# A change to a kernel

A Trainium2 kernel in raw Bass. Each change is traced through the code before it is run; then its result is given, and at the end why.

## The inputs

From the reference program:

~~~python
kernel_name = 'mk_seq_preln_d2_jaxref_r8_0fda52'
~~~

The reference program's inputs, by name, type and shape:

~~~text
L0_attn_x: float32 [2, 1024, 128]
L0_attn_norm_attn_w: float32 [128]
L0_attn_Wq: float32 [128, 128]
L0_attn_Wk: float32 [128, 32]
L0_attn_Wv: float32 [128, 32]
L0_attn_Wo: float32 [128, 128]
L0_attn_qn_w: float32 [8]
L0_attn_kn_w: float32 [8]
L0_attn_ssm_norm_w: float32 [128]
L0_attn_Wx: float32 [128, 320]
L0_attn_Wdt: float32 [64, 128]
L0_attn_bdt: float32 [128]
L0_attn_A_log: float32 [128, 128]
L0_attn_Dp: float32 [128]
L0_attn_Wsel: float32 [128, 128]
L0_attn_bsel: float32 [128]
L0_attn_sel_gate: float32 [128]
L0_attn_Wimp: float32 [128, 128]
L0_attn_bimp: float32 [128]
L0_attn_Wg: float32 [128, 128]
L0_attn_bg: float32 [128]
L0_attn_Wout: float32 [128, 128]
L0_attn_norm_ffn_w: float32 [128]
L0_attn_W1: float32 [128, 1024]
L0_attn_W2: float32 [512, 128]
L0_ffn_scores: float32 [512, 8]
L0_ffn_expert_weights: float32 [512, 2]
L0_ffn_expert_indices: int32 [512, 2]
L0_ffn_w1: float32 [8, 128, 512]
L0_ffn_w2: float32 [8, 512, 128]
L0_ffn_bias: float32 [128]
L1_attn_W_dq: float32 [32, 128]
L1_attn_W_uq: float32 [128, 32]
L1_attn_W_dkv: float32 [32, 128]
L1_attn_W_uk: float32 [128, 32]
L1_attn_W_uv: float32 [128, 32]
L1_attn_W_o: float32 [128, 128]
L1_ffn_w_r1: float32 [128, 32]
L1_ffn_b_r1: float32 [32]
L1_ffn_w_r2: float32 [32, 8]
L1_ffn_b_r2: float32 [8]
L1_ffn_w_h1: float32 [128, 32]
L1_ffn_b_h1: float32 [32]
L1_ffn_w_h2: float32 [32, 1]
L1_ffn_b_h2: float32 [1]
L1_ffn_expert_w1: float32 [8, 256, 64]
L1_ffn_expert_b1: float32 [8, 64]
L1_ffn_expert_w2: float32 [8, 64, 384]
L1_ffn_expert_b2: float32 [8, 384]
L1_ffn_w_s1: float32 [256, 64]
L1_ffn_b_s1: float32 [64]
L1_ffn_w_s2: float32 [64, 384]
L1_ffn_b_s2: float32 [384]
L1_ffn_shared_weight: float32 []
L1_ffn_w_f1: float32 [128, 256]
L1_ffn_b_f1: float32 [256]
L1_ffn_w_f2: float32 [256, 128]
L1_ffn_b_f2: float32 [128]
L1_ffn_integration_weight: float32 [128]
L1_ffn_mu: float32 [128]
~~~

## The kernel

This version passes the check below. Parts that the changes do not touch are left out, as marked.

~~~python
import numpy as np
import concourse.bass as bass
from concourse import mybir
from contextlib import ExitStack, contextmanager
F32 = mybir.dt.float32
BF16 = mybir.dt.bfloat16
I32 = mybir.dt.int32
ALU = mybir.AluOpType
ACT = mybir.ActivationFunctionType
AX = mybir.AxisListType
D = 128
BATCH, SEQ = 2, 1024
T = BATCH * SEQ
BLK = 512
# ... lines 15 to 42 left out
class Core:
    def __init__(self, nc, ctx):
        self.nc, self.ctx = nc, ctx
        self.sem_ctx, self.sems, self.stale = ctx, [], []
        pairs = [ctx.enter_context(nc.psum_tensor(f"banks{2 * i}_{2 * i + 1}", [128, 2, BLK], F32)) for i in range(4)]
        self.pair = [p[:, :, :] for p in pairs]
        self.bank = [pairs[i // 2][:, i % 2, :] for i in range(8)]
        self.warm = self.sb("warm", [1, 1])
        self.mats = self.sb("mats", [128, MTOT])
        self.cols = self.sb("cols", [128, len(COLS)])
        self.x = self.sb("x", [128, T])
        self.hn = self.sb("hn", [128, T])
    def sb(self, name, shape, dt=F32, ctx=None):
        return (ctx or self.ctx).enter_context(self.nc.sbuf_tensor(name, shape, dt))
    def sem(self, name):
        s = self.sem_ctx.enter_context(self.nc.semaphore(name))
        self.sems.append(s)
        return s
# ... lines 61 to 63 left out
        ctx = ExitStack()
# ... lines 65 to 73 left out
        for ctx, _ in self.stale:
# ... lines 75 to 80 left out
    def m(self, name, rows=128, lo=0, n=None):
        o = MOFF[name] + lo
        return self.mats[0:rows, o:o + (MATS[name] - lo if n is None else n)]
    def m_at(self, name, rows, cols=None):
        o = MOFF[name]
        cols = cols or slice(0, MATS[name])
        return self.mats[rows, o + cols.start:o + cols.stop]
    def c(self, name, rows=128):
        return self.c_at(name, slice(0, rows))
# ... lines 90 to 101 left out
def sl(i, w=BLK):
    return slice(i * w, (i + 1) * w)
Q_ORDER = [0, 0, 0, 1, 1, 1, 2, 2, 2]
K_ORDER = [0, 1, 2] * 3
def attention(k, tag, q_lin, k_lin, k_heads, v, causal, attn_t, front, units, tok=None, residual=False,
# ... lines 107 to 119 left out
    with ExitStack() as ctx:
# ... lines 121 to 164 left out
        for place in range(2 * NE):
# ... lines 166 to 197 left out
        normed = k.sem(f"{tag}_normed")
# ... lines 199 to 207 left out
        front.mparts_ready = mparts_ready
# ... lines 209 to 213 left out
        with nc.Block() as block:
            @block.sync
            def _(sp):
# ... lines 217 to 220 left out
                def load_part(i, p):
                    g, b = units[i]
                    if i == first_of[b]:
                        sp.wait_ge(front.sent[b][p], 32)
# ... lines 225 to 290 left out
            def _(pe):
# ... lines 292 to 309 left out
                def turn_max(i, half):
                    pe.wait_ge(mparts_ready[half], i + 1)
                    if i > 0:
                        pe.wait_ge(normed, 2 * i - 1 + (half if not causal else 0))
# ... lines 314 to 356 left out
                def turn_out(i, qb):
                    pe.wait_ge(osb_ready, 2 * i + qb + 1)
                    pe.wait_ge(normed, 2 * i + qb)
# ... lines 360 to 414 left out
                pe.wait_ge(normed, 16)
# ... lines 416 to 423 left out
            def _(act):
                def rows(i, half):
# ... lines 426 to 428 left out
                    nc.scalar.copy(mrow[:, half, :], turned[0:12, :]).then_inc(mrow_ready[half], 1)
                def out_copy(i, qb):
                    act.wait_ge(pv_done, NE * i + half_end[qb] + 1)
                    act.wait_ge(oturned, 2 * i + qb)
                    nc.scalar.copy(osb[:, :], out_acc[:, :]).then_inc(osb_ready, 1)
# ... lines 434 to 452 left out
                def stage(i):
# ... lines 454 to 458 left out
                    if i == first_of[b]:
                        front.v_wait(act, b)
                    heads = slice(g, g + 1) if shared else slice(4 * g, 4 * g + 4)
                    nc.scalar.copy(vst[i % 2][:, :, :, 0:HD], v[:, b * QT:(b + 1) * QT, heads, :]).then_inc(vstaged, 1)
# ... lines 463 to 470 left out
                for n in range(NBLK if not residual else 0):
                    act.wait_ge(final_turned, n + 1)
                    nc.scalar.copy(attn_t[:, sl(n)], k.bank[n % 2][:, :]).then_inc(final_copied, 1)
            @block.vector
            def _(dve):
# ... lines 476 to 501 left out
                def out_norm(i, qb):
                    dve.wait_ge(oturned, 2 * i + qb + 1)
                    dve.wait_ge(normed, 2 * i + qb)
# ... lines 505 to 509 left out
                    nc.vector.tensor_tensor(dst, tv[:, :, :, 0:8],
                                            rden[:, :, :].unsqueeze(3).to_broadcast([128, 4, 4, 8]), ALU.mult)\
                        .then_inc(normed, 1)
# ... lines 513 to 525 left out
                front.vector_first(dve)
                dve.wait_ge(const_ready, CONSTS)
                for n in range(own_from):
                    take_max(0, n)
                    front.vector_second(dve, n)
# ... lines 531 to 533 left out
                    body(i)
                out_norm(UNITS - 1, 1)
                for n in range(NBLK if residual else 0):
# ... lines 537 to 548 stand in the diff
        self.wc = k.sb("wc", [128, 320], ctx=ctx)
        self.wkt = k.sb("wkt", [32, 128], ctx=ctx)
# ... lines 551 to 556 stand in the diff
        self.rs_tok = k.sb("rs_tok", [128, NT], ctx=ctx)
        self.qparts = [scan.xparts[:, i, :] for i in range(3)]
        self.kparts = [scan.xparts[:, 3, sl(i)] for i in range(3)]
        self.stage = [k.sb(f"made_ahead{i}", [128, SEQ // TILE, TILE], ctx=ctx) for i in range(2)]
# ... lines 561 to 573 stand in the diff
        self.k_made = k.sem("front_k_made")
        self.sqk_ready = k.sem("front_sqk_ready")
        self.rot_made = k.sem("front_rot_made")
# ... lines 577 to 594 left out
        self.kept = scan.kept
        self.scan_in = k.sem("front_scan_in")
        self.part_ready = [[k.sem(f"front_part_ready{h}{p}") for p in range(3)] for h in range(2)]
        self.sent = [[k.sem(f"front_sent{h}{p}") for p in range(3)] for h in range(2)]
    def send(self, sp, h, p):
        sp.wait_ge(self.part_ready[h][p], 2)
        sp.dma_start(self.d["q_lin"][p][:, sl(h, SEQ)], self.qparts[p][:, sl(h, SEQ)]).then_inc(self.sent[h][p], 16)
        sp.wait_ge(self.part_ready[h][p], 3)
# ... lines 603 to 610 stand in the diff
        self.send(sp, 0, 2)
        load_part(0, 1)
        load_part(0, 2)
# ... lines 614 to 616 left out
    def sync_third(self, sp):
        sp.wait_ge(self.unit_ready, 6)
        sp.dma_start(self.scan.ct[:, :], self.d["ct_kept"]).then_inc(self.scan_in, 16)
        sp.dma_start(self.scan.bt[:, :], self.d["bt_kept"]).then_inc(self.scan_in, 16)
        for p in range(3):
            for g in range(4):
                sp.dma_start(self.scan.xparts[32 * p:32 * p + 32, g, :], self.d["xparts_kept"][p, sl(g, 32), :])\
# ... lines 624 to 627 left out
    def gpsimd_third(self, pool):
        nc, scan = self.k.nc, self.scan
# ... lines 630 to 632 left out
        for b in range(2):
            for jj in range(D // 16):
                for m in AHEAD_UNITS:
# ... lines 636 to 638 left out
                    stage, kept = self.stage[n % 2], self.kept[n % 2]
                    if n >= 2:
                        pool.wait_ge(kept, 16 * (n // 2))
# ... lines 642 to 645 left out
                    pool.dma_start(self.d["ahead"][n], stage[:, :, :]).then_inc(kept, 16)
                    n += 1
        for i in range(2):
            pool.wait_ge(self.kept[i], 16 * (n // 2))
# ... lines 650 to 679 left out
    def tensor_first(self, pe):
        k, nc = self.k, self.k.nc
        bank, wc = k.bank, self.wc
# ... lines 683 to 685 left out
        def rot(b):
            nc.tensor.matmul(bank[self.ROT_BANK[b]][:, :], self.wr[:, 0:128], k.x[:, sl(b)], start=True, stop=True)\
                .then_inc(self.rot_made, 1)
        def narrow(n, h, weights, sem):
# ... lines 690 to 692 left out
        def stat_c(n, h):
            for b in (2 * h, 2 * h + 1):
                last = nc.tensor.matmul(bank[n][sl(b, 32), :], k.m("stat_c"), self.sqc[b // 2][:, b % 2, :], start=True,
                                        stop=False, skip_group_check=True)
            last.then_inc(self.stat_c_done, 1)
        def stat_qk(n, h):
# ... lines 699 to 703 left out
            for b in (2 * h, 2 * h + 1):
                last = nc.tensor.matmul(bank[n][sl(b, 32), :], k.m_at("stat_k", sl(b, 32)), self.sqk[sl(b, 32), :],
                                        start=False, stop=True, skip_group_check=True)
            last.then_inc(self.s_made, 1)
        def spread(h):
            pe.wait_ge(self.rall_ready, h + 1)
            pe.wait_ge(self.cos_done, 3 * h + 3)
            for b in (2 * h, 2 * h + 1):
                nc.tensor.matmul(bank[self.Q_BANK[b]][:, :], k.m_at("spread_q", sl(b, 32)), self.rall[sl(b, 32), :],
                                 start=True, stop=True).then_inc(self.spread_made, 1)
            if h:
                pe.wait_ge(self.unit_ready, 3)
            for b in (2 * h, 2 * h + 1):
# ... lines 717 to 737 stand in the diff
        narrow(5, 0, self.wr[:, 128:160], self.kr_made)
        spread(0)
        pe.wait_ge(self.sin_done, 3)
        q(2)
        q(3)
        rot(2)
        narrow(7, 1, wc[:, 128:160], self.k_made)
        pe.wait_ge(self.unit_ready, 2)
        stat_c(2, 1)
        rot(3)
        narrow(5, 1, self.wr[:, 128:160], self.kr_made)
        stat_qk(2, 1)
        pe.wait_ge(self.sin_done, 4)
        for t in range(NT):
            last = nc.tensor.matmul(bank[6][:, sl(t, 32)], k.x[:, sl(t, TILE)], wc[:, 160:192], start=True, stop=True)
# ... lines 753 to 755 left out
        for j in range(4):
            last = nc.tensor.matmul(bank[5][:, sl(j, 4)], self.rall[:, sl(j, TILE)], k.m("pick_s"), start=True, stop=True)
# ... lines 758 to 764 left out
    def scalar_first(self, act):
        k, nc = self.k, self.k.nc
        bank = k.bank
# ... lines 768 to 782 left out
        def highs(h):
            for i, b in enumerate((2 * h, 2 * h + 1)):
                act.wait_ge(self.unit_ready, 3 * h + i + 1)
                nc.scalar.copy(self.qparts[0][:, sl(b)], self.q_main[b]).then_inc(self.part_ready[h][0], 1)
            act.wait_ge(self.unit_ready, 3 * h + 3)
            rows = sl(h, 64)
            nc.scalar.copy(self.kparts[0][rows, :], self.k_main[rows, :]).then_inc(self.part_ready[h][0], 1)
        def middles(h, rest):
            for i, b in enumerate((2 * h, 2 * h + 1)):
                act.wait_ge(rest, i + 1)
                nc.scalar.copy(self.qparts[1][:, sl(b)], self.q_rest[b]).then_inc(self.part_ready[h][1], 1)
            act.wait_ge(rest, 3)
            rows = sl(h, 64)
# ... lines 796 to 803 stand in the diff
        middles(0, self.rest_first)
        squares(1, 7)
        guess(1, 2)
    def scalar_second(self, act):
# ... lines 808 to 810 left out
        nc.scalar.copy(self.rs_tok[:, :], k.bank[5][:, 0:NT]).then_inc(self.rs_copied, 1)
        self.middles(1, self.rest_second)
    def vector_first(self, dve):
        k, nc = self.k, self.k.nc
        bank = k.bank
        link = linker(dve, self.own_dve)
        def cosines(h, n):
            for b in (2 * h, 2 * h + 1):
                dve.wait_ge(self.q_made, b + 1)
                dve.wait_ge(self.sqq_ready, b + 1)
                nc.vector.scalar_tensor_tensor(self.q_main[b], bank[self.Q_BANK[b]][:, :], k.c("qn"),
                                               self.tq[:, 0, sl(b % 2)], ALU.mult, ALU.mult).then_inc(self.cos_done, 1)
            rows = sl(h, 64)
            dve.wait_ge(self.sqk_ready, h + 1)
            nc.vector.scalar_tensor_tensor(self.k_main[rows, :], bank[n][rows, :], k.c_at("kn", rows), self.tk[rows, 0, :],
                                           ALU.mult, ALU.mult).then_inc(self.cos_done, 1)
# ... lines 827 to 843 left out
        def newton(h, n):
# ... lines 845 to 849 left out
            nc.vector.scalar_tensor_tensor(self.rall[rows, :], ya, 1.5, y0, ALU.add, ALU.mult)\
                .then_inc(self.rall_ready, 1)
        def unit(h):
            for i, b in enumerate((2 * h, 2 * h + 1)):
                dve.wait_ge(self.spread_made, 3 * h + i + 1)
                dve.wait_ge(self.roped, 3 * h + i + 1)
                nc.vector.tensor_tensor(self.q_main[b], self.q_main[b], bank[self.Q_BANK[b]][:, :], ALU.mult)\
                    .then_inc(self.unit_ready, 1)
            rows = sl(h, 64)
            dve.wait_ge(self.spread_made, 3 * h + 3)
            dve.wait_ge(self.roped, 3 * h + 3)
# ... lines 861 to 874 stand in the diff
        newton(0, 6)
        turned(1)
        turned_k(0)
# ... lines 878 to 915 left out
class ScanInputs:
    def __init__(self, k, ctx, kept):
        self.kept = kept
        self.bt = k.sb("bt", [128, T], ctx=ctx)
        self.ct = k.sb("ct", [128, T], ctx=ctx)
        self.b_turned = k.sb("b_turned", [128, NT, 128], ctx=ctx)
        self.x_turned = k.sb("x_turned", [128, NT, 128], ctx=ctx)
        self.xparts = k.sb("xparts", [128, 4, T], BF16, ctx)
# ... lines 924 to 939 stand in the diff
    y0 = k.sb("prep_guess", [128, BLK], ctx=ctx)
    ya = k.sb("prep_step", [128, BLK], ctx=ctx)
    centred = k.sem("prep_centred")
# ... lines 943 to 946 left out
    rall_ready = k.sem("prep_rall")
    own_dve = k.sem("prep_own_dve")
    xn = k.sb("xn", [128, T], ctx=ctx)
# ... lines 950 to 959 stand in the diff
    bias_ready = k.sem("prep_bias")
    ones_set = k.sem("prep_ones")
    xn_ready = k.sem("prep_xn")
# ... lines 963 to 969 left out
    bt_ready = k.sem("prep_bt")
    ct_ready = k.sem("prep_ct")
# ... lines 972 to 974 left out
    high_ready = k.sem("prep_high")
    rest_ready = k.sem("prep_rest")
    middle_ready = k.sem("prep_middle")
    low_ready = k.sem("prep_low")
    b_copied = k.sem("prep_b_copied")
    x_copied = k.sem("prep_x_copied")
# ... lines 981 to 986 stand in the diff
    for pair in ((0, 1), (2, 3)):
        order += [(what, b) for b in pair for what in ("B", "C")]
        order += [(what, b) for b in pair for what in ("imp", "g")]
        if pair[0] == 0:
            order += [("r1", b) for b in range(NB)]
    order += [("bturn", b) for b in range(NB)] + [("xturn", b) for b in range(NB)]
    place = {what: n for n, what in enumerate(order)}
    release = {"dr": dr_ready, "z": delta_ready, "sel": sel_ready, "B": bt_ready, "C": ct_ready, "imp": imp_ready,
               "g": gate_ready, "r1": hn_ready, "bturn": b_copied, "xturn": x_copied}
    def bank_of(what, b):
        return k.bank[place[(what, b)] % 8]
    with nc.Block() as block:
        @block.tensor
        def _(pe):
            def product(what, b):
                n = place[(what, b)]
# ... lines 1003 to 1006 left out
                if what == "dr":
                    pe.wait_ge(xn_ready, NB if b == 0 else b + 1)
# ... lines 1009 to 1024 left out
                elif what == "r1":
                    rows = sl(b, 32)
                    ins = nc.tensor.matmul(out[:, :], k.m_at("spread_1", rows).to_broadcast([32, 128]), rall[rows, :],
                                           start=True, stop=True)
                else:
                    src = bt if what == "bturn" else gate
                    if what == "bturn":
                        pe.wait_ge(bt_ready, b + 1)
# ... lines 1033 to 1036 left out
                ins.then_inc(made, 1)
            pe.wait_ge(consts_in, 32)
            for b in range(NB):
# ... lines 1040 to 1051 stand in the diff
                                 start=True, stop=True).then_inc(spread, 1)
            pe.wait_ge(rest_in, 16)
            for what, b in order:
                product(what, b)
        @block.scalar
        def _(act):
            link = linker(act, own_act)
            def ready(what, b):
                act.wait_ge(made, place[(what, b)] + 1)
                return bank_of(what, b)
            nc.scalar.preload_act_table_set("natural_log_exp_and_others")
# ... lines 1063 to 1068 stand in the diff
            act.wait_ge(rest_in, 16)
            nc.scalar.activation(a_neg, a_neg, ACT.Exp).then_inc(a_made, 1)
            for b in range(NB):
                out = ready("dr", b)
                nc.scalar.copy(dr[0:R_DT, sl(b)], out[0:R_DT, :]).then_inc(dr_ready, 1)
            for b in range(NB):
                out = ready("z", b)
# ... lines 1076 to 1079 left out
            for b in range(NB):
                out = ready("sel", b)
                nc.scalar.activation(xg[:, sl(b)], out[:, :], ACT.Sigmoid, bias=bsg[:, :], scale=k.c("sel_gate"))\
                    .then_inc(sel_ready, 1)
            for b in range(NB):
                out = ready("imp", b)
                nc.scalar.activation(imp[:, sl(b)], out[:, :], ACT.Sigmoid, bias=k.c("bimp")).then_inc(imp_ready, 1)
                out = ready("g", b)
                nc.scalar.activation(gate[:, sl(b)], out[:, :], ACT.Sigmoid, bias=k.c("bg")).then_inc(gate_ready, 1)
            for b in range(NB):
                act.wait_ge(dtx_ready, b + 1)
                nc.scalar.copy(parts[0][:, sl(b)], gate[:, sl(b)]).then_inc(high_ready, 1)
                if b == 0:
                    continue
                out = ready("bturn", b - 1)
                nc.scalar.copy(b_turned[:, sl(b - 1, 4), :].rearrange("p t m -> p (t m)"), out[:, :])\
                    .then_inc(b_copied, 1)
            out = ready("bturn", NB - 1)
            nc.scalar.copy(b_turned[:, sl(NB - 1, 4), :].rearrange("p t m -> p (t m)"), out[:, :]).then_inc(b_copied, 1)
# ... lines 1099 to 1106 stand in the diff
                dve.wait_ge(made, place[(what, b)] + 1)
                return bank_of(what, b)
# ... lines 1109 to 1117 stand in the diff
            nc.vector.scalar_tensor_tensor(rall[:, :], ya[:, :], 1.5, y0[:, :], ALU.add, ALU.mult)\
                .then_inc(rall_ready, 1)
            for b in range(NB):
                dve.wait_ge(spread, b + 1)
                dve.wait_ge(hc_ready, b + 1)
                nc.vector.scalar_tensor_tensor(xn[:, sl(b)], hc[:, sl(b)], k.c("ssm_norm_w"), k.bank[4 + b][:, :],
                                               ALU.mult, ALU.mult).then_inc(xn_ready, 1)
            for b in range(NB):
                dve.wait_ge(logs_ready, b + 1)
                out = ready("z", b)
                nc.vector.scalar_tensor_tensor(delta[:, sl(b)], out[:, :], 0.0, log1[:, sl(b)], ALU.max, ALU.add)\
                    .then_inc(delta_ready, 1)
            for b in range(NB):
                dve.wait_ge(sel_ready, b + 1)
                nc.vector.tensor_tensor(xg[:, sl(b)], xg[:, sl(b)], xn[:, sl(b)], ALU.mult).then_inc(xg_ready, 1)
            def gated(b):
                dve.wait_ge(imp_ready, b + 1)
                out = ready("B", b)
                nc.vector.tensor_tensor(bt[:, sl(b)], imp[:, sl(b)], out[:, :], ALU.mult).then_inc(bt_ready, 1)
                out = ready("C", b)
                nc.vector.tensor_tensor(ct[:, sl(b)], imp[:, sl(b)], out[:, :], ALU.mult).then_inc(ct_ready, 1)
# ... lines 1139 to 1143 left out
            def rest(b):
                dve.wait_ge(high_ready, b + 1)
                dve.wait_ge(dtx_ready, b + 1)
                nc.vector.tensor_tensor(log1[:, sl(b)], gate[:, sl(b)], parts[0][:, sl(b)], ALU.subtract)\
                    .then_inc(rest_ready, 1)
            def low(b):
                dve.wait_ge(middle_ready, b + 1)
                dve.wait_ge(rest_ready, b + 1)
                nc.vector.tensor_tensor(parts[2][:, sl(b)], log1[:, sl(b)], parts[1][:, sl(b)], ALU.subtract)\
                    .then_inc(low_ready, 1)
            gated(0)
            gated(1)
            for b in range(NB):
                out = ready("r1", b)
                nc.vector.tensor_tensor(k.hn[:, sl(b)], hc[:, sl(b)], out[:, :], ALU.mult).then_inc(hn_ready, 1)
            input_of(0)
            input_of(1)
            gated(2)
# ... lines 1162 to 1170 stand in the diff
            nc.gpsimd.memset(dr[R_DT:R_DT + 1, :], 1.0).then_inc(ones_set, 1)
            pool.wait_ge(ones_set, 1)
            pool.wait_ge(consts_in, 32)
# ... lines 1174 to 1178 left out
            for b in range(NB):
                pool.wait_ge(gate_ready, b + 1)
                pool.wait_ge(xg_ready, b + 1)
                nc.gpsimd.tensor_tensor(gate[:, sl(b)], gate[:, sl(b)], xg[:, sl(b)], ALU.mult).then_inc(xs_ready, 1)
        @block.sync
        def _(sp):
# ... lines 1185 to 1197 stand in the diff
    k.free_stale()
def scan_states(k, ctx, scan, dt_rows, ahead, ssm_in):
    nc = k.nc
    bt, ct, b_turned, x_turned, xparts = scan.bt, scan.ct, scan.b_turned, scan.x_turned, scan.xparts
    sel, a_neg = scan.sel, scan.a_neg
# ... lines 1203 to 1207 left out
    TURNED = [n for n in range(16) if n not in SPREAD + AHEAD_UNITS]
    NA = len(AHEAD_UNITS)
# ... lines 1210 to 1214 left out
    hc = [k.sb(f"hc{i}", [128, SEQ], ctx=ctx) for i in range(8)]
# ... lines 1216 to 1250 left out
    with nc.Block() as block:
        @block.sync
        def _(sp):
            def load(b, jj, n):
                row = dt_rows[bass.ds(32 * (n % 4) + 4 * jj + n // 4, 1), b * SEQ:(b + 1) * SEQ]
                u = UNITS * step_of(b, jj) + n
                if n + 2 in AHEAD_UNITS:
                    q = AHEAD_UNITS.index(n + 2)
                    place = NA * step_of(b, jj) + q
# ... lines 1260 to 1271 left out
        def _(pe):
            def fill(b, jj, n):
# ... lines 1274 to 1277 left out
                if n in TURNED:
                    t = turned_index(b, jj, n)
                    buf = ut[TURNED.index(n) % 2]
# ... lines 1281 to 1354 left out
        def _(act):
            nc.scalar.activation(k.warm[:, :], k.m("ident")[0:1, 0:1], ACT.Exp)
            def columns(b, jj):
# ... lines 1358 to 1361 left out
                nc.scalar.copy(a_now[:, :, :], src).then_inc(now_copied, 1)
                src = x_turned[:, 8 * b:8 * b + 8, :].rearrange("p t (g j) -> p t g j", g=4)
                nc.scalar.copy(x_now[:, :, :, :], src[:, :, :, bass.ds(4 * jj, 4)]).then_inc(now_copied, 1)
# ... lines 1365 to 1391 left out
        def _(dve):
            nc.vector.memset(zero[:, :], 0.0).then_inc(zeroed, 1)
            def unit(b, jj, n):
# ... lines 1395 to 1397 left out
                if n in SPREAD:
                    made = spread_index(b, jj, n) + 1
                    dve.wait_ge(dtx_spread, made)
                    b_rows = bt[:, b * SEQ:(b + 1) * SEQ].rearrange("p (h t) -> p h t", h=2)
                    nc.vector.tensor_tensor(pair[:, :, :], b_rows, pair[:, :, :], ALU.mult).then_inc(input_ready, 1)
                    dve.wait_ge(input_ready, made)
# ... lines 1404 to 1464 left out
class MiddleFront:
# ... lines 1466 to 1469 left out
    def __init__(self, k, d, ctx, attn_t, ssm_in, v):
        self.k, self.d, self.v = k, d, v
        self.attn_t, self.ssm_in = attn_t, ssm_in
# ... lines 1473 to 1485 left out
        self.fold = k.sb("lat_fold", [128, 256], ctx=ctx)
# ... lines 1487 to 1503 left out
        self.fold_made = k.sem("mid_fold_made")
        self.fold_copied = k.sem("mid_fold_copied")
# ... lines 1506 to 1531 left out
        self.sent = [[k.sem(f"mid_sent{h}{p}") for p in range(3)] for h in range(2)]
# ... lines 1533 to 1550 left out
    def send(self, sp, h, p):
        sp.wait_ge(self.part_ready[h][p], 4)
        for which, lin in enumerate((self.d["q_lin"], self.d["k_lin"])):
            sp.dma_start(lin[p][:, sl(h, SEQ)], self.halves[h][which][p]).then_inc(self.sent[h][p], 16)
# ... lines 1555 to 1589 left out
    def before_ring(self, sp, slot):
        for p in range(3 if slot else 0):
            sp.wait_ge(self.sent[2 - slot][p], 32)
    def centre(self, pe, n, b):
        nc, k = self.k.nc, self.k
        nc.tensor.matmul(k.bank[n][:, :], k.m("center"), k.x[:, sl(b)], start=True, stop=True).then_inc(self.c_made, 1)
# ... lines 1596 to 1606 left out
    def project(self, pe, b, nq, nk, nv):
        nc, k = self.k.nc, self.k
        x = k.hn[:, sl(b)]
        nc.tensor.matmul(k.bank[nq][:, :], self.fold[:, 0:128], x, start=True, stop=True).then_inc(self.proj_made, 1)
# ... lines 1611 to 1615 left out
    def tensor_first(self, pe):
        k, nc = self.k, self.k.nc
        bank, order, NC = k.bank, self.GLU_ORDER, self.CHUNKS
# ... lines 1619 to 1655 left out
        def beside(n):
            if n == 5:
# ... lines 1658 to 1660 left out
                nc.tensor.matmul(bank[7][0:32, 256:384], k.m("W_uv"), k.m("W_oT"), start=True, stop=True)\
                    .then_inc(self.fold_made, 1)
            if n == 7:
                pe.wait_ge(self.fold_copied, 2)
                nc.tensor.matmul(bank[7][0:32, 384:512], k.m("W_uk"), self.fold[:, 128:256], start=True, stop=True)\
                    .then_inc(self.fold_made, 1)
# ... lines 1667 to 1673 left out
            if n == 8:
                pe.wait_ge(self.fold_copied, 3)
                pe.wait_ge(self.rows_ready, 1)
                nc.tensor.matmul(bank[6][:, 0:128], k.m("W_dkv", 32), self.keff[:, :], start=True, stop=True)
                nc.tensor.matmul(bank[6][:, 128:256], k.m("W_dkv", 32), self.veff[:, :], start=True, stop=True)\
                    .then_inc(self.fold_made, 1)
            if n == 10:
                pe.wait_ge(self.fold_copied, 4)
# ... lines 1682 to 1706 left out
        def weights(e):
# ... lines 1708 to 1783 left out
        bank, order, NC = k.bank, self.GLU_ORDER, self.CHUNKS
# ... lines 1785 to 1859 left out
    def high(self, act, i, b, which, n):
        nc, k = self.k.nc, self.k
        act.wait_ge(self.proj_made, 3 * i + which + 1)
        nc.scalar.copy(self.part(which, 0, b), k.bank[n][:, :]).then_inc(self.part_ready[b // 2][0], 1)
# ... lines 1864 to 1873 left out
    def split(self, act, i, b):
        nc, k = self.k.nc, self.k
        for which in range(2):
            act.wait_ge(self.proj_made, 3 * i + which + 1)
            nc.scalar.copy(self.evac[which], k.bank[5 + which][:, :]).then_inc(self.evac_ready, 1)
            self.high(act, i, b, which, 5 + which)
        self.copy_v(act, i, b, 4)
        for which in range(2):
            act.wait_ge(self.rest_pool, which + 1)
            nc.scalar.copy(self.part(which, 1, b), self.evac[which]).then_inc(self.part_ready[0][1], 1)
    def v_wait(self, act, b):
        act.wait_ge(self.v_copied, 2 if b else 4)
    def vector_first(self, dve):
        k, nc = self.k, self.k.nc
        bank, order, NC = k.bank, self.GLU_ORDER, self.CHUNKS
# ... lines 1889 to 1951 left out
        def normed(i, n, out, slot, sem):
# ... lines 1953 to 1955 left out
        self.keep, self.group_newton, self.normed = keep, group_newton, normed
# ... lines 1957 to 1961 left out
        for n in range(4 * NC):
# ... lines 1963 to 1969 left out
            if n == 5:
                dve.wait_ge(self.fold_made, 1)
                nc.vector.tensor_copy(self.fold[:, :], bank[7][:, 0:256]).then_inc(self.fold_copied, 1)
                nc.vector.tensor_copy(self.veff[:, :], bank[7][0:32, 256:384]).then_inc(self.fold_copied, 1)
            if n == 7:
                dve.wait_ge(self.fold_made, 2)
                nc.vector.tensor_copy(self.keff[:, :], bank[7][0:32, 384:512]).then_inc(self.fold_copied, 1)
                dve.wait_ge(self.rows_made, 1)
                nc.vector.tensor_copy(self.rows[:, :], bank[6][0:3 * EXPERTS, :]).then_inc(self.rows_ready, 1)
            if n == 8:
                dve.wait_ge(self.fold_made, 3)
                nc.vector.tensor_copy(self.wkv[:, :], bank[6][:, 0:256]).then_inc(self.fold_copied, 1)
# ... lines 1982 to 2030 left out
def latent_layer(k, d, attn_t, ssm_in):
    with ExitStack() as ctx:
        v = k.sb("v1", [128, NT, HEADS, HD], ctx=ctx)
        front = MiddleFront(k, d, ctx, attn_t, ssm_in, v)
# ... lines 2035 to 2041 left out
def refine(k, d, ctx, y):
# ... lines 2043 to 2087 left out
    made = k.sem("control_made")
# ... lines 2089 to 2116 left out
    normed = k.sem("route_normed")
# ... lines 2118 to 2156 left out
    place = {g: n for n, g in enumerate(listed)}
# ... lines 2158 to 2170 left out
    with nc.Block() as block:
        @block.tensor
        def _(pe):
            def filler(n, w, count):
                for _ in range(count):
                    nc.tensor.matmul(k.bank[n][:, 0:w], k.m("center"), k.m("ew1", n=w), start=True, stop=True)
            def normalise():
                for b in range(NBLK):
                    nc.tensor.matmul(k.bank[b][:, :], k.m("center"), k.x[:, sl(b)], start=True, stop=True)\
# ... lines 2180 to 2199 left out
            def router():
                for b in range(NBLK):
                    pe.wait_ge(normed, b + 1)
# ... lines 2203 to 2247 left out
            def hidden(u, lo=0, hi=PAIRS + 1):
# ... lines 2249 to 2251 left out
                if u == 0:
                    pe.wait_ge(normed, NBLK)
# ... lines 2254 to 2267 left out
            def control(u, comp, s):
# ... lines 2269 to 2273 left out
                if s == SHARED:
                    pe.wait_ge(hid_ready, (PAIRS + 1) * (u + 1))
                    nc.tensor.matmul(out[:, :], k.m("w_s2", lo=comp * D, n=D), hid_s[u % 2][:, :], start=True,
                                     stop=True).then_inc(made, 1)
# ... lines 2278 to 2284 left out
                for p in range(PAIRS):
                    last = nc.tensor.matmul(out[:, :], w2[:, p, comp * D:(comp + 1) * D], hid_m[u % 2][:, s, p, :],
                                            start=False, stop=p == PAIRS - 1)
                    if p == PAIRS - 1:
                        last.then_inc(made, 1)
# ... lines 2290 to 2361 left out
        def _(act):
# ... lines 2363 to 2375 left out
            def first_block():
                act.wait_ge(turned, 2)
                nc.scalar.copy(picks[1][:, sl(0)], k.bank[7][:, :]).then_inc(picks_act, 1)
                for m in range(1, WIDE, 2):
                    act.wait_ge(widened, m + 1)
                    nc.scalar.copy(wide_out(0, m), k.bank[2 + m % 6][:, :]).then_inc(masks_act, 1)
            def ring(first, count):
                for n in range(first, first + count):
# ... lines 2384 to 2386 left out
                    if r < 2:
                        nc.scalar.copy(picks[r][:, sl(b)], src[:, :]).then_inc(ring_copied, 1)
                    else:
                        nc.scalar.copy(wide_out(b, r - 2), src[:, :]).then_inc(ring_copied, 1)
            def hidden(u):
                if u >= 1:
                    act.wait_ge(masked, 2 * u)
                if u >= 2:
                    act.wait_ge(made, first_of[u - 1])
# ... lines 2396 to 2404 left out
            def gates(u, s):
# ... lines 2406 to 2409 left out
                act.wait_ge(made, place[(u, 2, s)] + 1)
# ... lines 2411 to 2416 left out
            def alphas(u, s):
                if s == 0 and u > NBLK:
                    act.wait_ge(xn_ready, u)
                act.wait_ge(made, place[(u, 0, s)] + 1)
# ... lines 2421 to 2484 left out
        def _(dve):
            link = linker(dve, own_dve)
            def normalise():
# ... lines 2488 to 2494 left out
                for b in range(NBLK):
                    dve.wait_ge(norms_spread, b + 1)
                    dve.wait_ge(c_copied, b + 1)
                    nc.vector.tensor_tensor(xi[:, sl(b)], c_kept[b], k.bank[(5, 6, 7, 0)[b]][:, :], ALU.mult)\
                        .then_inc(normed, 1)
# ... lines 2500 to 2545 left out
            def mask(u):
# ... lines 2547 to 2552 left out
                if u >= 2:
                    dve.wait_ge(made, first_of[u - 1])
# ... lines 2555 to 2557 left out
            def read_beta(u):
                for s in (0, 1, SHARED):
                    dve.wait_ge(made, place[(u, 1, s)] + 1)
# ... lines 2561 to 2711 left out
def build_program(nc, d, y):
    with ExitStack() as ctx:
        k = Core(nc, ctx)
        scratch = {}
        for name, rows in (("q", HEADS), ("k", HEADS)):
            scratch[f"{name}_lin"] = nc.dram_tensor(f"{name}_lin", [3, rows * HD, T], BF16, kind="Internal").ap()
        scratch["dt_rows"] = nc.dram_tensor("dt_rows", [128, T], F32, kind="Internal").ap()
        d = {**d, **scratch}
        x_in = [k.sem(f"x_arrived{h}") for h in range(2)]
        consts_in = k.sem("consts_arrived")
        rest_in = k.sem("weights_arrived")
        for name in ("bt", "ct"):
            scratch[f"{name}_kept"] = nc.dram_tensor(f"{name}_kept", [128, T], F32, kind="Internal").ap()
        scratch["xparts_kept"] = nc.dram_tensor("xparts_kept", [3, 128, T], BF16, kind="Internal").ap()
        scratch["ahead"] = nc.dram_tensor("ahead", [T // SEQ * D // 16 * len(AHEAD_UNITS), 128, SEQ // TILE, TILE], F32,
# ... lines 2727 to 2730 left out
        with nc.Block() as block:
            @block.scalar
            def _(act):
                act.dma_start(k.mats[:, 0:first], d["mats"][:, 0:first]).then_inc(consts_in, 16)
                act.dma_start(k.cols[:, :], d["cols"]).then_inc(consts_in, 16)
            @block.sync
            def _(sp):
                for h in range(2):
                    sp.dma_start(k.x[:, sl(h, SEQ)], d["x"][:, sl(h, SEQ)]).then_inc(x_in[h], 16)
                sp.dma_start(k.mats[:, first:], d["mats"][:, first:]).then_inc(rest_in, 16)
        with ExitStack() as layer:
            attn_t = k.sb("attn_t", [128, T], ctx=layer)
            ssm_in = k.sb("ssm_in", [128, T], ctx=layer)
            with ExitStack() as kept:
                scan = ScanInputs(k, kept, ahead_kept)
# ... lines 2746 to 2755 stand in the diff
                latent_layer(k, d, attn_t, ssm_in)
        with k.scope():
            experts_of_layer1(k, d, y)
# ... lines 2759 to 2763 left out
def constants():
    i = np.arange(128)
    m = {"ident": np.eye(128), "center": np.eye(128) - 1.0 / D,
# ... lines 2767 to 2777 left out
    rot = np.zeros((128, 128))
# ... lines 2779 to 2786 left out
    rope_q = np.stack([np.cos(ang), np.sin(ang)], 1).astype(np.float32)
    rope_k = np.stack([rope_q[32 * c:32 * c + 32, :, (c % 2) * BLK:(c % 2 + 1) * BLK] for c in range(4)], 0)
    return {n: v.astype(np.float32) for n, v in m.items()}, rope_q, rope_k.reshape(128, 2, BLK)
def lay_out(inp):
# ... lines 2791 to 2795 left out
    m, rope_q, rope_k = constants()
# ... lines 2797 to 2816 left out
    put("qn", np.tile(h["qn_w"], 16))
    put("kn", np.tile(h["kn_w"], 16))
# ... lines 2819 to 2862 left out
~~~

## The check

Each version is built for the chip and then run in the instruction-level simulator with its race detector on. The run must end, and the outputs must be finite and agree with the reference within bounds. A version can fail by a data race, a semaphore race, a deadlock, NaN or inf, wrong values, a read of memory that it has not written, or a refusal by the build. The simulator fills memory that was never written with NaN and refuses most reads of bytes that still belong to an earlier tile.

## Change 1, to the kernel above

~~~diff
--- before.py
+++ after.py
@@ -537,12 +537,8 @@
                     dve.wait_ge(final_turned, n + 1)
                     nc.vector.tensor_tensor(k.x[:, sl(n)], k.x[:, sl(n)], k.bank[n % 2][:, :], ALU.add)\
                         .then_inc(final_copied, 1)
-class HybridFront:
-    Q_BANK = [0, 2, 1, 3]
-    ROT_BANK = [1, 3, 6, 0]
-    def __init__(self, k, d, ctx, scan, rall, sqc, v, attn_t):
-        self.k, self.d = k, d
-        self.scan, self.rall, self.sqc, self.v = scan, rall, sqc, v
+class FrontWeights:
+    def __init__(self, k, ctx, scan):
         self.wn = k.sb("wn", [128, 192], ctx=ctx)
         self.rotw = k.sb("rotw", [128, 128], ctx=ctx)
         self.rotk = k.sb("rotk", [32, 32], ctx=ctx)
@@ -551,6 +547,22 @@
         self.wr = k.sb("wr", [128, 160], ctx=ctx)
         self.tq = scan.bt[:, :].rearrange("p (c t) -> p c t", c=2)
         self.tk = k.sb("rope_k", [128, 2, BLK], ctx=ctx)
+        self.tables_in = k.sem("front_tables_in")
+        self.parts_kept = k.sem("front_parts_kept")
+        self.scaled = k.sem("front_scaled")
+        self.fold_made = k.sem("front_fold_made")
+        self.fold_copied = k.sem("front_fold_copied")
+        self.kturn_copied = k.sem("front_kturn_copied")
+        self.wr_made = k.sem("front_wr_made")
+        self.wr_ready = k.sem("front_wr_ready")
+class HybridFront:
+    Q_BANK = [0, 2, 1, 3]
+    ROT_BANK = [1, 3, 6, 0]
+    def __init__(self, k, d, ctx, scan, rall, sqc, v, attn_t, weights):
+        self.k, self.d = k, d
+        self.scan, self.rall, self.sqc, self.v = scan, rall, sqc, v
+        self.wc, self.wr, self.tq, self.tk = weights.wc, weights.wr, weights.tq, weights.tk
+        self.tables_in, self.parts_kept = weights.tables_in, weights.parts_kept
         self.sqq = [scan.ct[:, sl(i)] for i in range(2)]
         self.sqk, self.y0 = scan.ct[:, sl(2)], scan.ct[:, sl(3)]
         self.ya = k.sb("norm_step", [128, BLK], ctx=ctx)
@@ -561,13 +573,6 @@
         self.q_main = [attn_t[:, sl(b)] for b in blocks(T)]
         self.q_rest = [self.stage[b // 2].rearrange("p t m -> p (t m)")[:, sl(b % 2)] for b in blocks(T)]
         self.k_main, self.k_rest = (k.sb(f"front_work{i}", [128, BLK], ctx=ctx)[:, :] for i in range(2))
-        self.tables_in = k.sem("front_tables_in")
-        self.scaled = k.sem("front_scaled")
-        self.fold_made = k.sem("front_fold_made")
-        self.fold_copied = k.sem("front_fold_copied")
-        self.kturn_copied = k.sem("front_kturn_copied")
-        self.wr_made = k.sem("front_wr_made")
-        self.wr_ready = k.sem("front_wr_ready")
         self.stat_c_done = k.sem("front_stat_c_done")
         self.q_made = k.sem("front_q_made")
         self.sqq_ready = k.sem("front_sqq_ready")
@@ -603,8 +608,7 @@
         lin = self.d["k_lin"][p, 0:32, sl(h, SEQ)].rearrange("c (n t) -> n c t", n=2)
         sp.dma_start(lin, self.kparts[p][sl(h, 64), :]).then_inc(self.sent[h][p], 16)
     def sync_first(self, sp, load_part):
-        sp.dma_start(self.tq, self.d["rope_q"]).then_inc(self.tables_in, 16)
-        sp.dma_start(self.tk[:, :, :], self.d["rope_k"]).then_inc(self.tables_in, 16)
+        sp.wait_ge(self.parts_kept, 48)
         self.send(sp, 0, 0)
         self.send(sp, 0, 1)
         load_part(0, 0)
@@ -717,21 +721,10 @@
                 last = nc.tensor.matmul(bank[4][sl(b, 32), :], k.m_at("spread_k", sl(b, 32)), self.rall[sl(b, 32), :],
                                         start=True, stop=True)
             last.then_inc(self.spread_made, 1)
-        pe.wait_ge(self.scaled, 3)
-        nc.tensor.matmul(bank[4][:, 0:192], k.m("center"), self.wn[:, :], start=True, stop=True)
-        nc.tensor.matmul(bank[4][:, 192:320], self.wn[:, 0:128], k.m("center"), start=True, stop=True)
-        nc.tensor.matmul(bank[4][0:32, 320:448], self.wn[:, 128:160], k.m("center"), start=True, stop=True)\
-            .then_inc(self.fold_made, 1)
-        pe.wait_ge(self.fold_copied, 1)
         q(0)
-        pe.wait_ge(self.kturn_copied, 1)
-        nc.tensor.matmul(bank[5][:, 0:128], wc[:, 192:320], self.rotw[:, :], start=True, stop=True)
-        nc.tensor.matmul(bank[5][:, 128:160], self.wkt[:, :], self.rotk[:, :], start=True, stop=True)\
-            .then_inc(self.wr_made, 1)
         q(1)
         narrow(4, 0, wc[:, 128:160], self.k_made)
         stat_c(6, 0)
-        pe.wait_ge(self.wr_ready, 1)
         rot(0)
         stat_qk(6, 0)
         rot(1)
@@ -796,8 +789,6 @@
             nc.scalar.copy(self.kparts[1][rows, :], self.k_rest[rows, :]).then_inc(self.part_ready[h][1], 1)
         self.guess, self.squares, self.highs, self.middles = guess, squares, highs, middles
         nc.scalar.preload_act_table_set("natural_log_exp_and_others")
-        act.wait_ge(self.fold_copied, 1)
-        nc.scalar.copy(self.wkt[:, :], bank[4][0:32, 320:448]).then_inc(self.kturn_copied, 1)
         squares(0, 4)
         guess(0, 6)
         highs(0)
@@ -861,14 +852,6 @@
             nc.vector.tensor_tensor(self.k_main[rows, :], self.k_main[rows, :], bank[4][rows, :], ALU.mult)\
                 .then_inc(self.unit_ready, 1)
         rows = slice(0, 64)
-        nc.vector.tensor_scalar_mul(self.wn[:, :], k.m_at("Wq", slice(0, 128), slice(0, 192)), k.c("norm_attn_w"))\
-            .then_inc(self.scaled, 1)
-        nc.vector.tensor_scalar_mul(self.rotw[:, :], k.m("rot"), k.c("qn")).then_inc(self.scaled, 1)
-        nc.vector.tensor_scalar_mul(self.rotk[:, :], k.m("rot", 32, n=32), k.c("kn", 32)).then_inc(self.scaled, 1)
-        dve.wait_ge(self.fold_made, 1)
-        nc.vector.tensor_copy(self.wc[:, :], bank[4][:, 0:320]).then_inc(self.fold_copied, 1)
-        dve.wait_ge(self.wr_made, 1)
-        nc.vector.tensor_copy(self.wr[:, :], bank[5][:, 0:160]).then_inc(self.wr_ready, 1)
         dve.wait_ge(self.tables_in, 32)
         cosines(0, 4)
         turned(0)
@@ -924,16 +907,16 @@
         self.sel = k.sb("sel", [96, 32], BF16, ctx)
         self.a_neg = k.m("A_log")
 AHEAD_UNITS = [3, 5, 7, 11, 13, 15]
-def hybrid_attention(k, d, scan, rall, sqc, ssm_in, attn_t):
+def hybrid_attention(k, d, scan, rall, sqc, ssm_in, attn_t, weights):
     with ExitStack() as ctx:
         v = k.sb("v", [128, NT, KV, HD], ctx=ctx)
-        front = HybridFront(k, d, ctx, scan, rall, sqc, v, attn_t)
+        front = HybridFront(k, d, ctx, scan, rall, sqc, v, attn_t, weights)
         attention(k, "attn0", by_head(d["q_lin"]), by_head(d["k_lin"][:, 0:32]), KV, v, False, attn_t, front,
                   [(g, b) for g in range(GROUPS) for b in range(2)], ssm_in, probs=sqc)
-def prepare_scan(k, d, x_in, consts_in, rest_in, scan, hc, rall, sqc):
+def prepare_scan(k, d, x_in, consts_in, rest_in, scan, hc, rall, sqc, weights):
     with ExitStack() as ctx:
-        prepare(k, d, ctx, x_in, consts_in, rest_in, scan, hc, rall, sqc)
-def prepare(k, d, ctx, x_in, consts_in, rest_in, scan, hc, rall, sqc):
+        prepare(k, d, ctx, x_in, consts_in, rest_in, scan, hc, rall, sqc, weights)
+def prepare(k, d, ctx, x_in, consts_in, rest_in, scan, hc, rall, sqc, fw):
     nc = k.nc
     bt, ct, b_turned, x_turned = scan.bt, scan.ct, scan.b_turned, scan.x_turned
     sel, a_neg = scan.sel, scan.a_neg
@@ -950,10 +933,10 @@
     xg = k.sb("xg", [128, T], ctx=ctx)
     imp = k.sb("imp", [128, T], ctx=ctx)
     gate = k.sb("gate", [128, T], ctx=ctx)
+    parts = [k.sb(f"xparts_lin{i}", [128, T], BF16, ctx) for i in range(3)]
     delta = k.sb("delta", [128, T], ctx=ctx)
     log1 = k.sb("log1", [128, T], ctx=ctx)
     dr = k.sb("dr", [R_DT + 1, T], ctx=ctx)
-    parts = [k.sb(f"xparts_lin{i}", [128, T], BF16, ctx) for i in range(3)]
     bsg = k.sb("bsg", [128, 1], ctx=ctx)
     made = k.sem("prep_made")
     spread = k.sem("prep_spread")
@@ -981,6 +964,7 @@
     a_made = k.sem("prep_a")
     tables = k.sem("prep_tables")
     sent = k.sem("prep_sent")
+    bt_sent = k.sem("prep_bt_sent")
     own_act = k.sem("prep_own_act")
     NB = NBLK
     order = [(what, b) for what in ("dr", "z", "sel") for b in range(NB)]
@@ -1040,12 +1024,24 @@
                 pe.wait_ge(x_in[b // 2], 16)
                 nc.tensor.matmul(k.bank[b][:, :], k.m("center"), k.x[:, sl(b)], start=True, stop=True)\
                     .then_inc(centred, 1)
+            pe.wait_ge(fw.scaled, 3)
+            fold = k.bank[5]
+            nc.tensor.matmul(fold[:, 0:192], k.m("center"), fw.wn[:, :], start=True, stop=True)
+            nc.tensor.matmul(fold[:, 192:320], fw.wn[:, 0:128], k.m("center"), start=True, stop=True)
+            nc.tensor.matmul(fold[0:32, 320:448], fw.wn[:, 128:160], k.m("center"), start=True, stop=True)\
+                .then_inc(fw.fold_made, 1)
             for b in range(NB):
                 pe.wait_ge(sqc_ready, b + 1)
                 last = nc.tensor.matmul(k.bank[4][sl(b, 32), :], k.m("stat_c"), sqc[b // 2][:, b % 2, :], start=True, stop=True,
                                         skip_group_check=True)
             last.then_inc(stats_made, 1)
+            pe.wait_ge(fw.fold_copied, 1)
+            pe.wait_ge(fw.kturn_copied, 1)
+            nc.tensor.matmul(k.bank[6][:, 0:128], fw.wc[:, 192:320], fw.rotw[:, :], start=True, stop=True)
+            nc.tensor.matmul(k.bank[6][:, 128:160], fw.wkt[:, :], fw.rotk[:, :], start=True, stop=True)\
+                .then_inc(fw.wr_made, 1)
             pe.wait_ge(rall_ready, 1)
+            pe.wait_ge(fw.wr_ready, 1)
             for b in range(NB):
                 rows = sl(b, 32)
                 nc.tensor.matmul(k.bank[4 + b][:, :], k.m_at("spread_s", rows).to_broadcast([32, 128]), rall[rows, :],
@@ -1063,6 +1059,8 @@
             for b in range(NB):
                 act.wait_ge(centred, b + 1)
                 nc.scalar.activation(sqc[b // 2][:, b % 2, :], k.bank[b][:, :], ACT.Square).then_inc(sqc_ready, 1)
+            act.wait_ge(fw.fold_made, 1)
+            nc.scalar.copy(fw.wkt[:, :], k.bank[5][0:32, 320:448]).then_inc(fw.kturn_copied, 1)
             act.wait_ge(stats_made, 1)
             link(nc.scalar.activation(y0[:, :], k.bank[4][:, :], ACT.Ln, bias=k.c("stat_eps")))
             nc.scalar.activation(y0[:, :], y0[:, :], ACT.Exp, scale=-0.5).then_inc(guessed, 1)
@@ -1099,8 +1097,6 @@
             for b in range(NB):
                 act.wait_ge(rest_ready, b + 1)
                 nc.scalar.copy(parts[1][:, sl(b)], log1[:, sl(b)]).then_inc(middle_ready, 1)
-                out = ready("xturn", b)
-                nc.scalar.copy(x_turned[:, sl(b, 4), :].rearrange("p t m -> p (t m)"), out[:, :]).then_inc(x_copied, 1)
         @block.vector
         def _(dve):
             def ready(what, b):
@@ -1109,9 +1105,17 @@
             link = linker(dve, own_dve)
             dve.wait_ge(consts_in, 32)
             nc.vector.tensor_tensor(bsg[:, :], k.c("bsel"), k.c("sel_gate"), ALU.mult).then_inc(bias_ready, 1)
+            nc.vector.tensor_scalar_mul(fw.wn[:, :], k.m_at("Wq", slice(0, 128), slice(0, 192)), k.c("norm_attn_w"))\
+                .then_inc(fw.scaled, 1)
+            nc.vector.tensor_scalar_mul(fw.rotw[:, :], k.m("rot"), k.c("qn")).then_inc(fw.scaled, 1)
+            nc.vector.tensor_scalar_mul(fw.rotk[:, :], k.m("rot", 32, n=32), k.c("kn", 32)).then_inc(fw.scaled, 1)
             for b in range(NB):
                 dve.wait_ge(sqc_ready, b + 1)
                 nc.vector.tensor_copy(hc[:, sl(b)], k.bank[b][:, :]).then_inc(hc_ready, 1)
+            dve.wait_ge(fw.fold_made, 1)
+            nc.vector.tensor_copy(fw.wc[:, :], k.bank[5][:, 0:320]).then_inc(fw.fold_copied, 1)
+            dve.wait_ge(fw.wr_made, 1)
+            nc.vector.tensor_copy(fw.wr[:, :], k.bank[6][:, 0:160]).then_inc(fw.wr_ready, 1)
             dve.wait_ge(guessed, 1)
             link(nc.vector.scalar_tensor_tensor(ya[:, :], k.bank[4][:, :], k.c("stat_eps"), y0[:, :], ALU.add, ALU.mult))
             link(nc.vector.scalar_tensor_tensor(ya[:, :], ya[:, :], -0.5, y0[:, :], ALU.mult, ALU.mult))
@@ -1162,9 +1166,14 @@
             input_of(2)
             gated(3)
             input_of(3)
+            def turned_x(b):
+                out = ready("xturn", b)
+                nc.vector.tensor_copy(x_turned[:, sl(b, 4), :].rearrange("p t m -> p (t m)"), out[:, :])\
+                    .then_inc(x_copied, 1)
             for b in range(NB):
                 rest(b)
             for b in range(NB):
+                turned_x(b)
                 low(b)
         @block.gpsimd
         def _(pool):
@@ -1185,13 +1194,21 @@
             for h in range(2):
                 sp.wait_ge(delta_ready, 2 * h + 2)
                 sp.dma_start(d["dt_rows"][:, sl(h, SEQ)], delta[:, sl(h, SEQ)]).then_inc(sent, 16)
-            for ready, buf, kept in ((bt_ready, bt, "bt_kept"), (ct_ready, ct, "ct_kept")):
-                sp.wait_ge(ready, NB)
-                sp.dma_start(d[kept], buf[:, :]).then_inc(sent, 16)
-            for p, ready in enumerate((high_ready, middle_ready, low_ready)):
-                sp.wait_ge(ready, NB)
-                sp.dma_start(d["xparts_kept"][p], parts[p][:, :]).then_inc(sent, 16)
-            sp.wait_ge(sent, 16 * 7)
+            sp.dma_start(fw.tk[:, :, :], d["rope_k"]).then_inc(fw.tables_in, 16)
+            sp.wait_ge(bt_ready, NB)
+            sp.dma_start(d["bt_kept"], bt[:, :]).then_inc(bt_sent, 16)
+            sp.wait_ge(ct_ready, NB)
+            sp.dma_start(d["ct_kept"], ct[:, :]).then_inc(sent, 16)
+            sp.wait_ge(high_ready, NB)
+            sp.dma_start(d["xparts_kept"][0], parts[0][:, :]).then_inc(fw.parts_kept, 16)
+            sp.wait_ge(bt_sent, 16)
+            sp.wait_ge(made, place[("bturn", NB - 1)] + 1)
+            sp.dma_start(fw.tq, d["rope_q"]).then_inc(fw.tables_in, 16)
+            sp.wait_ge(middle_ready, NB)
+            sp.dma_start(d["xparts_kept"][1], parts[1][:, :]).then_inc(fw.parts_kept, 16)
+            sp.wait_ge(low_ready, NB)
+            sp.dma_start(d["xparts_kept"][2], parts[2][:, :]).then_inc(fw.parts_kept, 16)
+            sp.wait_ge(sent, 16 * 3)
 def scan_whole(k, d, scan, ssm_in):
     with ExitStack() as ctx:
         scan_states(k, ctx, scan, d["dt_rows"], d["ahead"], ssm_in)
@@ -2746,10 +2763,11 @@
                 with ExitStack() as normed:
                     rall = k.sb("norms", [128, BLK], ctx=normed)
                     sqc = [k.sb(f"centred_squares{i}", [128, 2, BLK], ctx=normed) for i in range(2)]
+                    weights = FrontWeights(k, normed, scan)
                     with k.scope():
-                        prepare_scan(k, d, x_in, consts_in, rest_in, scan, ssm_in, rall, sqc)
+                        prepare_scan(k, d, x_in, consts_in, rest_in, scan, ssm_in, rall, sqc, weights)
                     with k.scope():
-                        hybrid_attention(k, d, scan, rall, sqc, ssm_in, attn_t)
+                        hybrid_attention(k, d, scan, rall, sqc, ssm_in, attn_t, weights)
                 with k.scope():
                     scan_whole(k, d, scan, ssm_in)
             with k.scope():
~~~

### Trace

1. Hunks in order.
   - `FrontWeights` is split out of `HybridFront`. It holds wn, rotw, rotk, wc, wkt, wr, tq (an alias of `scan.bt`), tk and eight semaphores, and adds `parts_kept`.
   - `sync_first` loses the two table loads and gains `sp.wait_ge(self.parts_kept, 48)`.
   - The fold matmuls (bank 4) and wr matmuls (bank 5) leave `tensor_first`, with their waits. The wkt copy leaves `scalar_first`. The scalings and the wc and wr copies leave `vector_first`.
   - `parts` is allocated before `delta`. `bt_sent` is new.
   - `prepare` receives the fold in bank 5, wr in bank 6, the wkt copy on ScalarE, and the scalings and wc/wr copies on VectorE.
   - The `xturn` evacuation moves from ScalarE to VectorE.
   - The sync tail of `prepare` is rewritten. Its last wait becomes `16 * 3`.
   - `build_program` creates the weights in `normed`.

2. Does any moved semaphore count break? `scaled` gets three increments and PE waits 3. `fold_made`, `fold_copied`, `kturn_copied`, `wr_made` and `wr_ready` each get one increment and are awaited at 1. `tables_in` gets 16 from rope_k and 16 from rope_q, and VectorE waits 32, the full sum. `parts_kept` gets 3 × 16 = 48, awaited at 48. `sent` now gets 16 from each of two dt_rows halves and 16 from ct, which is 48 = `16 * 3`. `bt_sent` gets 16. All counts agree.

3. Can the new order deadlock? PE runs four centre matmuls, waits `scaled` (VectorE reaches it after `consts_in`), folds, and then waits `sqc_ready`. ScalarE squares four blocks, waits `fold_made`, copies wkt, and waits `stats_made`. VectorE copies hc four times, waits `fold_made`, copies wc, and waits `wr_made`. PE issues the stat matmuls, then waits `fold_copied` and `kturn_copied`, both of which precede any VectorE or ScalarE wait on later PE work. PE then makes wr, waits `rall_ready` and `wr_ready`, and VectorE supplies both. No cycle stands in the printed lines.

4. Is PSUM reuse around banks 4 to 7 ordered? The four centre outputs use banks 0–3, stats use bank 4, the fold bank 5 and wr bank 6. The fold writes columns 0–191, 192–319 and 320–447, which is 448 of 512. The spread matmuls rewrite `k.bank[4 + b]` only after `wr_ready` (VectorE has finished with bank 6, and earlier in its program with bank 5), and after `kturn_copied` (ScalarE has finished with bank 5). Writers against readers are closed by those waits, and in bank 4 by `rall_ready`.

5. What of reader against reader in bank 5? The new lines are, on ScalarE, `act.wait_ge(fw.fold_made, 1)` then `nc.scalar.copy(fw.wkt[:, :], k.bank[5][0:32, 320:448])`, and on VectorE, `dve.wait_ge(fw.fold_made, 1)` then `nc.vector.tensor_copy(fw.wc[:, :], k.bank[5][:, 0:320])`. Both reads are released by the same increment. The partitions overlap in 0–31, so bank and quadrant are shared although the columns are disjoint. The Trainium skill's PSUM page states that a ScalarE read with a VectorE read of one bank × quadrant raises PSUM_COLLISION, disjoint columns included.

6. Does some other edge order the two reads? The removed ScalarE line was `act.wait_ge(self.fold_copied, 1)`, which made ScalarE follow the VectorE copy. The new one waits on the producer only. ScalarE's next wait is `stats_made`. VectorE, before its copy, waited `sqc_ready` up to 4, which precedes the wkt copy on ScalarE's queue. No increment issued after the wkt copy is awaited by VectorE before the wc copy: `kturn_copied` is awaited by PE alone. Nor does ScalarE await `fold_copied`. The two accesses are unordered in both directions.

7. Does the neighbouring code treat such pairs as needing order? The hc copy reads bank b only after `dve.wait_ge(sqc_ready, b + 1)`, so VectorE follows the ScalarE read of that bank. The bank 4 reads are ordered through `guessed`. Bank 5 is the one pair without a link. In time, ScalarE's copy may finish while VectorE is still on hc block 3, so real overlap depends on the schedule; the missing order does not.

8. Who writes the moved mats operands? `k.m_at("Wq", ...)` and `k.m("rot")` are read on VectorE after `consts_in` 32 only. `consts_in` covers `mats[:, 0:first]`; the remainder arrives under `rest_in`, which VectorE does not await there. The value of `first` and the order of MATS are left out, and neither is changed by the diff. Before the change the printed early PE work in `prepare` needed `center`, `stat_c` and `spread_s` before its `rest_in` wait, and Wq was read only in the following phase. If Wq or rot lies past `first`, the read is unordered with the DMA write. This stays open.

9. Is overwriting `scan.bt` with rope_q closed? The sync queue awaits `bt_sent` 16, so the store of bt has landed, and `made` at `place[("bturn", 3)] + 1`, so PE has read bt for all four blocks. VectorE writes of bt are covered by `bt_ready` NB. The printed lines close it.

10. Is the xturn move sound? `turned_x(b)` waits `made`, copies bank to x_turned and increments `x_copied`. ScalarE still does `middle_ready` from `rest_ready`, and `low(b)` waits `middle_ready`. VectorE issues all four rests before the first `turned_x`, so ScalarE is never starved.

11. Are parts stores in flight past the block harmful? `prepare` may end before `parts_kept` reaches 48. y0 and ya (2 KiB each), then xn, xg, imp and gate (8 KiB each) put parts near 36–48 KiB of that region, if no left-out buffer stands between. The front's v, norm_step, rs_tok, stages and work buffers end near 16 KiB. Attention's own buffers are left out, so what covers 36–48 KiB cannot be settled. The sync queue's own loads follow the 48 wait.

12. Weighing: the bank 5 pair is a printed, unordered ScalarE/VectorE access of one bank and quadrant, with the ordering wait replaced. The Wq read and the parts stores are further possible races that left-out lines decide. Counts and progress hold. The forecast is a race reported on PSUM bank 5, or on mats; the residual doubt is whether the detector counts two reads as a conflict.

Verdict before the run: it fails with a data race (chance of passing: 27 in 100).

### Result

The version failed with a data race.

~~~text
PsumBankConflict: PSUM bank conflict (core 0): Activation READ(banks4_5) and the earlier DVE READ(banks4_5) both use PSUM bank 5, partitions 0-31, and nothing orders them: the earlier instruction is DVE instruction #9 and engine Activation is only synchronized with DVE instructions through #4.
Prior Instruction I-343 : DVE TensorCopy wait:S[front_fold_made]>=1 out=[dt.float32@wc_set:[[320, 128], [1, 320]]] in=[dt.float32@banks4_5_set+512:[[1024, 128], [1, 320]]]  update:S[front_fold_copied]++1
Current Instruction I-239 : ACT TensorCopy wait:S[front_fold_made]>=1 out=[dt.float32@wkt_set:[[128, 32], [1, 128]]] in=[dt.float32@banks4_5_set+832:[[1024, 32], [1, 128]]]  update:S[front_kturn_copied]++1
~~~

## Trying a fix

Steps 5 to 7 found this. DVE instruction #9 is the `wc` copy I-343, Activation's I-239 is the `wkt` copy; both wait only on `front_fold_made`, and Activation knows DVE through #4. A repair can supply the removed order: ScalarE awaiting `fold_copied`.

~~~diff
--- before.py
+++ after.py
@@ -1060,5 +1060,5 @@
                 act.wait_ge(centred, b + 1)
                 nc.scalar.activation(sqc[b // 2][:, b % 2, :], k.bank[b][:, :], ACT.Square).then_inc(sqc_ready, 1)
-            act.wait_ge(fw.fold_made, 1)
+            act.wait_ge(fw.fold_copied, 1)
             nc.scalar.copy(fw.wkt[:, :], k.bank[5][0:32, 320:448]).then_inc(fw.kturn_copied, 1)
             act.wait_ge(stats_made, 1)
~~~

`fold_copied` rises once, when the `wc` copy completes, and that copy waited `fold_made`, so ScalarE follows both the matmuls and the read. From ScalarE, VectorE needs only `sqc_ready`, which ScalarE has already given, and PE makes the fold before any wait on ScalarE, so no cycle forms. No count or space changes. Remaining doubt: the early `Wq` and `rot` reads against the weights load, and the part stores still in flight past the block, the latter of which the first fault may have hidden. Chance of passing: 77 in 100.

The patched version passed the check.

The run confirms that awaiting `fold_copied` orders the two bank 5 reads. The removed order is not the only one that would serve: the `wc` copy on VectorE could instead wait for `kturn_copied`, which would order the same pair the other way round. It also found no fault in the early `Wq` and `rot` reads or in the part stores that the forecast doubted; the patched version was not run on a chip. The patch cures the fault and leaves the fold in `prepare`. It gives up the overlap of the `wkt` copy with VectorE's `hc` and `wc` copies.

## Why change 1 failed

The rule comes from the message and from the Trainium skill's PSUM page: ScalarE and VectorE reads of one bank × quadrant collide even at disjoint columns, raising `PSUM_COLLISION` with mostly wrong data. Before the change, ScalarE's wait on `fold_copied` kept its copy behind VectorE's. A chip would be harmed whenever the reads overlap in time; whether they do here is not run.

The trace in hindsight. The forecast of a failure was right, by the right cause. Steps 5 and 6 decided it, and both hold. The result settles the doubt in step 12, whether two reads count as a conflict: they do. Steps 8 and 11 rested on left-out lines, namely the value of `first` and attention's own buffers. The patched version keeps the Wq and rot reads and the parts stores unchanged and passes the check, so neither is a fault that the check finds; the chip is not run.

To carry over. When accesses to a PSUM bank are moved or their waits are changed, compare every pair of accesses on different engines, two reads included, by bank and 32-partition quadrant. For each pair that shares both, confirm that some chain of waits orders the two with each other; for two readers, a wait of each on the producer alone does not.
